# A change to a kernel

A Trainium2 kernel in raw Bass. Each change is traced through the code before it is run; then its result is given, and at the end why.

## The inputs

From the reference program:

~~~python
kernel_name = 'mk_seq_preln_d2_jaxref_r8_26b24a'
~~~

The reference program's inputs, by name, type and shape:

~~~text
L0_attn_x: float32 [2, 1024, 128]
L0_attn_ln_scale: float32 [128]
L0_attn_ln_bias: float32 [128]
L0_attn_Wq: float32 [128, 1024]
L0_attn_Wkv: float32 [128, 512]
L0_attn_qn_scale: float32 [64]
L0_attn_qn_bias: float32 [64]
L0_attn_kn_scale: float32 [64]
L0_attn_kn_bias: float32 [64]
L0_attn_Wout: float32 [1024, 128]
L0_ffn_W1: float32 [8, 128, 512]
L0_ffn_b1: float32 [8, 512]
L0_ffn_W2: float32 [8, 512, 128]
L0_ffn_b2: float32 [8, 128]
L0_ffn_Wr: float32 [128, 8]
L0_ffn_br: float32 [8]
L0_ffn_gamma: float32 [128]
L0_ffn_beta: float32 [128]
L1_attn_key_in: float32 [256, 4, 128]
L1_attn_value_in: float32 [256, 4, 128]
L1_attn_ln_g: float32 [128]
L1_attn_ln_b: float32 [128]
L1_attn_Wu: float32 [256, 128]
L1_attn_bu: float32 [256]
L1_attn_Wv: float32 [256, 128]
L1_attn_bv: float32 [256]
L1_attn_Wb: float32 [128, 128]
L1_attn_bb: float32 [128]
L1_attn_qqw: float32 [128]
L1_attn_qqb: float32 [128]
L1_attn_qkw: float32 [128]
L1_attn_qkb: float32 [128]
L1_attn_lqw: float32 [128]
L1_attn_lqb: float32 [128]
L1_attn_lkw: float32 [128]
L1_attn_lkb: float32 [128]
L1_attn_Wo: float32 [128, 256]
L1_attn_bo: float32 [128]
L1_attn_w_rel: float32 [127]
L1_ffn_w_gate: int32 [384, 128]
L1_ffn_w_up: int32 [384, 128]
L1_ffn_w_down: int32 [128, 384]
~~~

## The kernel

This version passes the check below. Parts that the changes do not touch are left out, as marked.

~~~python
from contextlib import ExitStack
import numpy as np
import concourse.bass as bass
from concourse import mybir
F32 = mybir.dt.float32
F32R = mybir.dt.float32r
I32 = mybir.dt.int32
U32 = mybir.dt.uint32
ALU = mybir.AluOpType
ACT = mybir.ActivationFunctionType
AX_X = mybir.AxisListType.X
P = 128
BATCH, SEQ, DIM = 2, 1024, 128
TILES = SEQ // P
HEADS, GROUPS, DH = 16, 4, 64
INNER, KV = HEADS * DH, GROUPS * DH
# ... lines 17 to 20 left out
EH, S = 256, 128
UVB = 2 * EH + S
CHUNK = 64
HID1 = 384
HT = HID1 // P
SCALE1 = 1.0 / 127.0
LN_EPS, ATT_EPS = 1e-5, 1e-6
TURNED = HEADS // 2 + GROUPS
UNITS = 4
BLOCKS = HEADS // 2 * TILES // 2
BODY = 4
BODIES = BLOCKS // BODY
# ... lines 33 to 38 stand in the diff
CHUNKS = BATCH * TILES // T
PAIRED = [0, 2, 1, 3]
LNS = 4 * CHUNKS
W_UVB, W_O, W_GATE, W_UP, W_DOWN, W_TILES = 0, 5, 7, 10, 13, 16
def column(v):
    return v.rearrange("(p a) -> p a", a=1)
def row(v):
    return v.rearrange("(a n) -> a n", a=1)
def everywhere(v, parts=P):
    return v.partition_broadcast(parts)
def over_last(t, n):
    return t.unsqueeze(2).broadcast_to([t.shape[0], t.shape[1], n])
def over_mid(t, m):
    return t.unsqueeze(1).broadcast_to([t.shape[0], m, t.shape[1]])
def build(nc, a, turn, out):
    with ExitStack() as ctx:
        def sb(name, shape, dt=F32, where=ctx):
            return where.enter_context(nc.sbuf_tensor(name, shape, dt))
        def sem(name):
            return ctx.enter_context(nc.semaphore(name))
        psum = ctx.enter_context(nc.psum_tensor("psum", [P, 4096], F32))
        x = sb("x", [P, BATCH, TILES, DIM])
        xv = [a["L0_attn_x"][b].rearrange("(p j) d -> p j d", j=TILES) for b in range(BATCH)]
        ident = sb("ident", [P, P])
        wt = sb("wt", [P, W_TILES * P])
        gamma = sb("gamma", [P, DIM])
        beta = sb("beta", [P, DIM])
# ... lines 66 to 76 left out
        first_layer(nc, a, xv, x, ident, wt, psum, sb, sem, shared)
        rest(nc, a, x, ident, wt, psum, sb, sem, out, shared, turn)
def first_layer(nc, a, xv, x, ident, wt, psum, sb, sem, c):
    with ExitStack() as own:
        def mine(name, shape, dt=F32):
            return sb(name, shape, dt, own)
        wqkv = mine("wqkv", [P, QKV])
        wmean = mine("wmean", [P, NORMED])
        wout = mine("wout", [P, HEADS // 2, DIM])
# ... lines 86 to 92 left out
        qh = mine("qh", [P, HEADS // 2, SEQ], F32R)
        ql = mine("ql", [P, HEADS // 2, SEQ], F32R)
        kh = mine("kh", [P, GROUPS, SEQ], F32R)
        kl = mine("kl", [P, GROUPS, SEQ], F32R)
        vb = mine("vb", [P, GROUPS, TILES, DH])
        qs = [mine(f"qs{i}", [P, UNITS, P], F32R) for i in range(BODY)]
        qm = [mine(f"qm{i}", [P, UNITS, P], F32R) for i in range(BODY)]
        kg = mine("kg", [P, SEQ], F32R)
        kgl = mine("kgl", [P, SEQ], F32R)
        vg = mine("vg", [P, TILES, DH])
        PT = TILES * 2 * QB
        space = mine("space", [P, 12 * SEQ])
        pt = [space[:, i * PT:(i + 1) * PT].rearrange("p (k q) -> p k q", k=TILES) for i in range(2)]
        work = space[:, 2 * PT:]
        acc = [work[:, i * 2 * QB:(i + 1) * 2 * QB] for i in range(2)]
        ot = [work[:, (4 + i) * QB:(5 + i) * QB] for i in range(2)]
# ... lines 109 to 115 stand in the diff
        spaces = []
        for size in (NORMED * DH, SEQ, TURNED * P, TURNED * P, TURNED * P, NORMED * DH, NORMED * DH):
            spaces.append(space[:, at:at + size])
            at += size
        hsq = spaces[0]
        xnt = spaces[1]
        qn = spaces[2][:, 0:INNER].rearrange("p (h d) -> p h d", d=DH)
        kn = spaces[2][:, INNER:].rearrange("p (g t d) -> p g t d", t=2, d=DH)
        t1 = [t.rearrange("p (h q) -> p h q", q=P) for t in spaces[3:5]]
        qk_raw = spaces[5:7]
        cen = [space[:, (3 + i) * SEQ:(4 + i) * SEQ].rearrange("p (j d) -> p j d", d=DIM) for i in range(BATCH)]
        sq = [space[:, (5 + i) * SEQ:(6 + i) * SEQ] for i in range(BATCH)]
# ... lines 128 to 136 left out
        dve_step = sem("dve_step")
# ... lines 138 to 145 left out
        xnt_made = sem("xnt_made")
# ... lines 147 to 156 left out
        v_made = sem("v_made")
# ... lines 158 to 165 left out
        q_in = [sem(f"q_in{i}") for i in range(BODY)]
        k_in = [sem(f"k_in{i}") for i in range(4)]
        v_in = [sem(f"v_in{i}") for i in range(4)]
        scored = sem("scored")
        max_made = sem("max_made")
        max_turned = sem("max_turned")
        max_placed = sem("max_placed")
        key_scored = sem("key_scored")
        exp_made = sem("exp_made")
        pool_added = sem("pool_added")
        late_added = sem("late_added")
        pv_made = sem("pv_made")
        sums_made = sem("sums_made")
        rinv_made = sem("rinv_made")
        ot_made = sem("ot_made")
        y_made = sem("y_made")
# ... lines 182 to 188 left out
                 (c["rel"][:, 2:3], everywhere(a["L1_attn_w_rel"][CHUNK - 1:CHUNK]))]
        biases = [a["L1_attn_bu"][0:P], a["L1_attn_bu"][P:EH], a["L1_attn_bv"][0:P], a["L1_attn_bv"][P:EH], a["L1_attn_bb"]]
        small += [(c["uvb_bias"][:, e:e + 1], column(v)) for e, v in enumerate(biases)]
        small += [(c["qk_cols"][:, n:n + 1], column(a[f"L1_attn_{v}"])) for n, v in enumerate(("qqw", "qkw", "qqb", "qkb"))]
        mine_small = [(aln_s[:, :], column(a["L0_attn_ln_scale"])), (aln_b[:, :], column(a["L0_attn_ln_bias"])),
                      (wout[:, :, :], a["L0_attn_Wout"].rearrange("(h p) d -> p h d", p=P))]
        for half in range(2):
            rows = slice(half * DH, (half + 1) * DH)
# ... lines 197 to 204 stand in the diff
        def exists(beta, part, back):
            return {"first": beta >= back, "mid": True, "last": beta < back}[part]
        block = own.enter_context(nc.Block())
        @block.sync
        def _(sp):
            sp.dma_start(x[:, 0], xv[0]).then_inc(x_in[0], 16)
            sp.dma_start(x[:, 1], xv[1]).then_inc(x_in[1], 16)
# ... lines 212 to 217 left out
            with sp.Fori(0, BATCH) as b:
                def load_q(i, beta, wait=True):
                    n = BODY * i + beta
                    to = beta % BODY
                    if wait:
                        sp.wait_ge(key_scored, (b * BLOCKS + n - BODY + 1) * TILES)
                    at = bass.ds(n * QB, QB)
                    for h in range(2):
                        rows, cols = slice(h * DH, (h + 1) * DH), slice(2 * h, 2 * h + 2)
                        high = qh[rows, :, :].bitcast(F32).rearrange("p h q -> p (h q)")[:, at]
                        low = ql[rows, :, :].bitcast(F32).rearrange("p h q -> p (h q)")[:, at]
                        for dst, src in ((qs[to][0:DH, cols, :], high), (qs[to][DH:P, cols, :], low), (qm[to][0:DH, cols, :], high)):
                            sp.dma_start(dst.rearrange("p u q -> p (u q)").bitcast(F32), src).then_inc(q_in[to], 16)
                def load_k(i, quarter, wait=True):
                    if wait:
                        sp.wait_ge(key_scored, (b * BLOCKS + BODY * i - 1) * TILES + 2 * quarter + 2)
                    at = slice(quarter * QB, (quarter + 1) * QB)
                    sp.dma_start(kg[:, at].bitcast(F32), kh[:, :, at].bitcast(F32)[:, bass.ds(i // 2, 1), :].rearrange("p g k -> p (g k)")).then_inc(k_in[quarter], 16)
                    sp.dma_start(kgl[0:KR, at].bitcast(F32), kl[0:KR, :, at].bitcast(F32)[:, bass.ds(i // 2, 1), :].rearrange("p g k -> p (g k)")).then_inc(k_in[quarter], 16)
                def load_v(i, quarter, wait=True):
                    if wait:
                        sp.wait_ge(pv_made, (b * BLOCKS + BODY * i - 1) * TILES + 2 * quarter + 2)
                    at = slice(2 * quarter, 2 * quarter + 2)
                    sp.dma_start(vg[:, at, :], vb[:, i // 2, at, :]).then_inc(v_in[quarter], 16)
                def body(i, last):
# ... lines 243 to 252 stand in the diff
                for t in range(4):
                    for made in (keys_low_made, v_made):
                        sp.wait_ge(made, TILES * b + 2 * t + 2)
                    load_k(0, t, wait=False)
                    load_v(0, t, wait=False)
                    for made in (high_made, low_made):
                        sp.wait_ge(made, TILES * b + 2 * t + 2)
# ... lines 260 to 262 left out
                with sp.Fori(1, BODIES - 1) as i:
                    body(i, last=False)
                body(BODIES - 1, last=True)
        @block.gpsimd
        def _(pool):
            pool.memset(ident[:, :], 0.0).then_inc(pool_step, 1)
            pool.memset(c["ones_square"][:, :], 1.0).then_inc(pool_step, 1)
            pool.wait_ge(pool_step, 1)
            pool.affine_select(out=ident[:, :], in_=ident[:, :], compare_op=ALU.not_equal, fill=1.0, base=0,
                               pattern=[[-1, P]], channel_multiplier=1).then_inc(ident_made, 1)
            pool.wait_ge(ident_made, 1)
            pool.memset(kl[DH:KR, :, :].bitcast(F32), 1.0).then_inc(pool_step, 1)
            pool.wait_ge(pool_step, 3)
            with pool.Fori(0, BATCH) as b:
                def high(j):
                    at = slice(j * P, (j + 1) * P)
                    pool.wait_ge(t1_keys_made, TILES * b + j + 1)
                    pool.sem_inc(pool_step, 1)
                    pool.tensor_scalar(kh[:, :, at], t1[j % 2][:, HEADS // 2:, :], 1.0, 0.0, ALU.mult, ALU.add)\
                        .then_inc(keys_high_made, 1)
                    pool.wait_ge(keys_high_made, TILES * b + j + 1)
                    pool.tensor_tensor(kl[0:DH, :, at], t1[j % 2][0:DH, HEADS // 2:, :], kh[0:DH, :, at].bitcast(F32),
# ... lines 285 to 287 left out
                    pool.tensor_scalar(qh[:, :, at], t1[j % 2][:, 0:HEADS // 2, :], 1.0, 0.0, ALU.mult, ALU.add)\
                        .then_inc(high_made, 1)
                for j in range(TILES):
                    pool.wait_ge(kn_made, TILES * b + j + 1)
                    pool.sem_inc(pool_step, 1)
                    pool.tensor_scalar(kn[:, :, 1, :], kn[:, :, 0, :], 1.0, 0.0, ALU.mult, ALU.add).then_inc(twin_made, 1)
# ... lines 294 to 296 left out
                def slot(i, beta, part):
                    if not exists(beta, part, 1):
                        return
                    m = b * BLOCKS + BODY * i + beta - 1
                    par = (beta - 1) % 2
                    for kt in range(1, TILES if part != "last" else LATE):
                        pool.wait_ge(exp_made, m * TILES + kt + 1)
                        if kt == 1:
                            if exists(beta, part, 3):
                                pool.wait_ge(sums_made, m - 1)
                        else:
                            pool.wait_ge(pool_added, m * (TILES - 1) + kt - 1)
                        pool.tensor_tensor(acc[par], pt[par][:, 0, :] if kt == 1 else acc[par], pt[par][:, kt, :], ALU.add)\
                            .then_inc(pool_added, 1)
                for beta in range(BODY):
                    slot(0, beta, "first")
                with pool.Fori(1, BODIES) as i:
                    for beta in range(BODY):
                        slot(i, beta, "mid")
                slot(BODIES, 0, "last")
        @block.tensor
        def _(pe):
            pe.wait_ge(ident_made, 1)
            for b in range(BATCH):
                pe.wait_ge(xn_made, b + 1)
                for j in range(TILES):
                    last = pe.transpose(psum[:, b * SEQ + j * P:b * SEQ + (j + 1) * P], cen[b][:, j, :], ident[:, :])
# ... lines 324 to 326 left out
            for t in range(W_TILES):
                last = pe.transpose(psum[:, 2 * SEQ + t * P:2 * SEQ + (t + 1) * P], raw[:, t * P:(t + 1) * P], ident[:, :])
# ... lines 329 to 331 left out
            with pe.Fori(0, BATCH) as b:
                def project(j):
                    if j:
                        pe.wait_ge(raw_made, TILES * b + j)
                        pe.wait_ge(v_made, TILES * b + j)
# ... lines 337 to 344 left out
                pe.wait_ge(x_added, FIRST + b * BLOCKS)
                for j in range(TILES):
                    if j + 2 < TILES:
                        project(j + 2)
                    pe.wait_ge(qn_made, TILES * b + j + 1)
                    if j:
                        pe.wait_ge(t1_made, TILES * b + j)
                    pe.wait_ge(twin_made, TILES * b + j + 1)
                    for h in range(TURNED):
                        last = pe.transpose(qnt[:, h * P:(h + 1) * P], spaces[2][:, h * P:(h + 1) * P], ident[:, :])
# ... lines 355 to 398 stand in the diff
                        for h in range(2):
# ... lines 400 to 440 stand in the diff
            act.dma_start(raw[:, 0:2 * P].rearrange("p (t d) -> p t d", t=2), a["L1_attn_Wu"].rearrange("(t p) d -> p t d", p=P)).then_inc(r_in, 16)
            act.dma_start(raw[:, 2 * P:4 * P].rearrange("p (t d) -> p t d", t=2), a["L1_attn_Wv"].rearrange("(t p) d -> p t d", p=P)).then_inc(r_in, 16)
            act.dma_start(raw[:, 4 * P:5 * P], a["L1_attn_Wb"]).then_inc(r_in, 16)
            act.dma_start(raw[:, W_O * P:W_GATE * P], a["L1_attn_Wo"]).then_inc(r_in, 16)
            act.dma_start(rawi[:, 0:HID1].rearrange("p (t d) -> p t d", t=HT), a["L1_ffn_w_gate"].rearrange("(t p) d -> p t d", p=P)).then_inc(r_in, 16)
            act.dma_start(rawi[:, HID1:2 * HID1].rearrange("p (t d) -> p t d", t=HT), a["L1_ffn_w_up"].rearrange("(t p) d -> p t d", p=P)).then_inc(r_in, 16)
            act.dma_start(rawi[:, 2 * HID1:3 * HID1], a["L1_ffn_w_down"]).then_inc(r_in, 16)
# ... lines 448 to 454 left out
            for b in range(BATCH):
                act.wait_ge(xn_turned, b + 1)
                act.activation((xnt, xkeep)[b], psum[:, b * SEQ:(b + 1) * SEQ], ACT.Identity, bias=aln_b[:, 0:1], scale=aln_s[:, 0:1])\
                   .then_inc((xnt_made, keep_made)[b], 1)
            act.wait_ge(w_turned, 1)
            act.activation(wt[:, 0:SEQ], psum[:, 2 * SEQ:3 * SEQ], ACT.Copy)
            act.activation(wt[:, SEQ:2 * SEQ], psum[:, 3 * SEQ:4 * SEQ], ACT.Copy).then_inc(w_kept, 1)
            with act.Fori(0, BATCH) as b:
                def scale(j):
                    act.wait_ge(qn_turned, TILES * b + j + 1)
                    if j >= 2:
                        act.wait_ge(high_made, TILES * b + j - 1)
                        act.wait_ge(low_made, TILES * b + j - 1)
                        act.wait_ge(keys_low_made, TILES * b + j - 1)
                    act.activation(t1[j % 2][:, HEADS // 2:, :].rearrange("p h q -> p (h q)"), qnt[:, HEADS // 2 * P:], ACT.Identity,
                                   bias=qk_o[:, 1:2], scale=qk_s[:, 1:2]).then_inc(t1_keys_made, 1)
                    act.activation(t1[j % 2][:, 0:HEADS // 2, :].rearrange("p h q -> p (h q)"), qnt[:, 0:HEADS // 2 * P], ACT.Identity,
                                   bias=qk_o[:, 0:1], scale=qk_s[:, 0:1]).then_inc(t1_made, 1)
                def out_of_psum(j):
# ... lines 474 to 476 left out
                    act.activation(qk_raw[j % 2], qkv[:, 0:NORMED * DH], ACT.Copy).then_inc(raw_made, 1)
                    act.activation(vb[:, :, j, :], qkv[:, NORMED * DH:QKV].rearrange("p (g d) -> p g d", d=DH), ACT.Copy).then_inc(v_made, 1)
                out_of_psum(0)
                for j in range(TILES):
# ... lines 481 to 485 left out
                    act.activation(hst[:, 1, :], hst[:, 0, :], ACT.Sqrt, bias=eps[:, 0:1], scale=1.0 / DH).then_inc(hroot_made, 1)
                    if j:
                        scale(j - 1)
                scale(TILES - 1)
                def slot(i, beta, part):
                    if not exists(beta, part, 1):
                        return
                    m = b * BLOCKS + BODY * i + beta - 1
                    par = (beta - 1) % 2
                    for kt in range(TILES):
                        act.wait_ge(key_scored, m * TILES + kt + 1)
                        if exists(beta, part, 3):
# ... lines 498 to 504 stand in the diff
                    for beta in range(BODY):
                        slot(i, beta, "mid")
                slot(BODIES, 0, "last")
# ... lines 508 to 515 stand in the diff
                dve.tensor_reduce(st[:, b, 0, :], xb, AX_X, ALU.add).then_inc(dve_step, 1)
                dve.wait_ge(dve_step, steps + 1)
                dve.tensor_scalar(st[:, b, 0, :], st[:, b, 0, :], 1.0 / DIM, None, ALU.mult).then_inc(dve_step, 1)
                dve.wait_ge(dve_step, steps + 2)
                dve.tensor_tensor(cen[b], xb, over_last(st[:, b, 0, :], DIM), ALU.subtract).then_inc(cen_made, 1)
                steps += 2
            for b in range(BATCH):
                dve.wait_ge(sq_made, b + 1)
                dve.tensor_reduce(st[:, b, 1, :], sq[b].rearrange("p (j d) -> p j d", d=DIM), AX_X, ALU.add).then_inc(dve_step, 1)
                steps += 1
                dve.wait_ge(dve_step, steps)
                dve.tensor_scalar(st[:, b, 1, :], st[:, b, 1, :], (1.0 + ATT_EPS) / DIM, ATT_EPS * LN_EPS, ALU.mult, ALU.add).then_inc(var_made, 1)
            for b in range(BATCH):
                dve.wait_ge(root_made, b + 1)
                dve.reciprocal(st[:, b, 3, :], st[:, b, 2, :]).then_inc(dve_step, 1)
                steps += 1
                dve.wait_ge(dve_step, steps)
                dve.tensor_tensor(cen[b], cen[b], over_last(st[:, b, 3, :], DIM), ALU.mult).then_inc(xn_made, 1)
            dve.wait_ge(r_in, 16 * N_RAW)
            dve.tensor_scalar(raw[:, W_GATE * P:], rawi[:, :], SCALE1, None, ALU.mult).then_inc(w_float, 1)
            dve.wait_ge(w_in, 32)
            heads = wqkv[:, 0:NORMED * DH].rearrange("p (h d) -> p h d", d=DH)
            dve.tensor_reduce(wmean[:, :], heads, AX_X, ALU.add).then_inc(dve_step, 1)
            dve.wait_ge(dve_step, steps + 1)
            dve.tensor_scalar(wmean[:, :], wmean[:, :], 1.0 / DH, None, ALU.mult).then_inc(dve_step, 1)
            dve.wait_ge(dve_step, steps + 2)
            dve.tensor_tensor(heads, heads, over_last(wmean[:, :], DH), ALU.subtract).then_inc(w_centred, 1)
            dve.wait_ge(c_in, 16 * N_SMALL)
            dve.tensor_scalar(qk_s[:, 0:1], qk_s[:, 0:1], DH ** -0.5, None, ALU.mult).then_inc(dve_step, 1)
            dve.tensor_scalar(qk_o[:, 0:1], qk_o[:, 0:1], DH ** -0.5, None, ALU.mult).then_inc(dve_step, 1)
            dve.wait_ge(shared_in, 16 * len(small))
            dve.wait_ge(keep_made, 1)
            with dve.Fori(0, BATCH) as b:
# ... lines 549 to 552 left out
                for j in range(TILES):
                    n = TILES * b + j
                    dve.wait_ge(hsq_made, n + 1)
                    dve.tensor_reduce(hst[:, 0, :], hsq.rearrange("p (h d) -> p h d", d=DH), AX_X, ALU.add)\
                       .then_inc(hsum, 1)
                    dve.wait_ge(hroot_made, n + 1)
                    dve.reciprocal(hst[:, 2, :], hst[:, 1, :]).then_inc(hinv_made, 1)
                    dve.wait_ge(hinv_made, n + 1)
                    if j:
                        dve.wait_ge(qn_turned, n)
                    dve.wait_ge(raw_made, n + 1)
                    heads_raw = qk_raw[j % 2].rearrange("p (h d) -> p h d", d=DH)
                    dve.tensor_tensor(kn[:, :, 0, :], heads_raw[:, HEADS:, :], over_last(hst[:, 2, HEADS:], DH), ALU.mult).then_inc(kn_made, 1)
                    dve.tensor_tensor(qn, heads_raw[:, 0:HEADS, :], over_last(hst[:, 2, 0:HEADS], DH), ALU.mult).then_inc(qn_made, 1)
                    if j >= 2:
                        low(j - 2)
# ... lines 569 to 606 stand in the diff
                    slot(0, beta, "first")
                with dve.Fori(1, BODIES) as i:
                    for beta in range(BODY):
# ... lines 610 to 615 stand in the diff
                    dve.wait_ge(exp_made, m * TILES + kt + 1)
                    if kt > LATE + 1:
                        dve.wait_ge(late_added, b * (TILES - LATE - 2) + kt - LATE - 1)
                    if kt == TILES - 1:
# ... lines 620 to 626 stand in the diff
    with ExitStack() as own:
        def mine(name, shape, dt=F32):
            return sb(name, shape, dt, own)
        stats = mine("stats", [P, LNS, T, 6])
        mv = mine("mv", [P, LNS, T, 2])
        inv = mine("inv", [P, LNS, 2, T])
        minus = mine("minus", [P, CHUNKS, T])
        half_power = mine("half_power", [P, 2 * T])
# ... lines 635 to 667 left out
        exp_made = sem("exp2_made")
# ... lines 669 to 710 left out
        def wide(m):
            return psum[:, (m % 4) * CW:(m % 4 + 1) * CW]
        def by_token(m):
            return psum[:, (4 + m % 2) * CW:(5 + m % 2) * CW]
        def other(m):
            return psum[:, (6 + m % 2) * CW:(7 + m % 2) * CW]
        FIRST_IN = CHUNKS * UP
        FIRST_PAIR = FIRST_IN + CHUNKS * IN
        def wait_wide(pe, m):
# ... lines 720 to 724 left out
            elif m < FIRST_PAIR:
# ... lines 726 to 731 left out
        OTHER = ([("rows", n) for n in range(8)]
# ... lines 733 to 735 left out
        def wait_other(pe, m):
# ... lines 737 to 741 left out
            elif kind == "turned_q":
# ... lines 743 to 765 left out
        def _(pool):
# ... lines 767 to 769 left out
            def root(k, both=False):
                roots[0] += 1
                pool.wait_ge(var_made, roots[0])
                flat = inv[:, k, 0:2 if both else 1, :].rearrange("p s t -> p (s t)")
                pool.tensor_tensor(flat, flat, half_power[:, 0:2 * T if both else T], ALU.pow).then_inc(inv_made, 1)
            def shortcut(ch):
# ... lines 776 to 778 left out
                pool.tensor_tensor(minus[:, ch, :], mv[:, k, :, 0], inv[:, k, 0, :], ALU.mult).then_inc(pool_step, 1)
                pool.tensor_tensor(xb[:, ch, :, :], xc(ch), over_mid(bo[:, :], T), ALU.add).then_inc(pool_step, 1)
                pool.wait_ge(pool_step, 1 + 4 * ch + 2)
                pool.tensor_scalar(minus[:, ch, :], minus[:, ch, :], -1.0, 0.0, ALU.mult, ALU.add).then_inc(pool_step, 1)
                pool.wait_ge(pool_step, 1 + 4 * ch + 3)
                for t in range(T):
                    last = pool.tensor_scalar(yb[:, t, :], xc(ch)[:, t, :], inv[:, k, 0, t:t + 1], minus[:, ch, t:t + 1], ALU.mult, ALU.add)
                last.then_inc(pool_step, 1)
                pool.wait_ge(pool_step, 1 + 4 * ch + 4)
                pool.tensor_tensor(xb[:, ch, :, :], xb[:, ch, :, :], yb[:, :, :], ALU.add).then_inc(short_made, 1)
            def products(h):
# ... lines 790 to 792 left out
                for n, (l, m) in ((1, (1, 0)), (2, (1, 1))):
                    last = pool.tensor_tensor(vu[:, n, :, :], uvb[:, 2 * m + h, 2:4, :], uvb[:, 2 * l + h, 0:2, :], ALU.mult)
# ... lines 795 to 797 left out
            for ch in range(CHUNKS):
                pool.tensor_tensor(xb[:, ch, :, :], xc(ch), over_mid(beta[:, :], T), ALU.add).then_inc(beta_added, 1)
            for ch in range(CHUNKS):
                root(CHUNKS + ch)
                root(2 * CHUNKS + ch, both=True)
# ... lines 803 to 810 left out
        def _(pe):
# ... lines 812 to 816 left out
            def turn(n, ch):
                pe.wait_ge(rows_made, n + 1)
                at = next_other()
                for t in range(T):
                    last = pe.transpose(at[:, t * P:(t + 1) * P], y0[:, ch, t, :], ident[:, :])
# ... lines 822 to 939 left out
        def _(act):
            def keep(n, ch, scale=None, bias=None, total=None):
                act.wait_ge(rows_turned, n + 1)
                at = other(OTHER.index(("rows", n)))
                if scale is None:
                    act.activation(turned[:, ch, :], at, ACT.Copy, **({} if total is None else dict(accum_out=total))).then_inc(rows_kept, 1)
                else:
                    act.activation(turned[:, ch, :], at, ACT.Identity, bias=bias, scale=scale).then_inc(rows_kept, 1)
# ... lines 948 to 962 left out
            def relus(h):
                for i, n in enumerate((0, 2, 1)):
# ... lines 965 to 967 left out
                    act.activation(kern[:, n, :], other(OTHER.index(("dots", 4 * h + i + 1))), ACT.Relu, bias=c["rel"][:, n:n + 1],
                                   scale=1.0 / CHUNK).then_inc(relu_made, 1)
# ... lines 970 to 977 left out
            for b in range(BATCH):
# ... lines 979 to 981 left out
                act.activation(router[:, b, 2, :], router[:, b, 1, :], ACT.Exp, accum_out=wv[:, b, 2:3]).then_inc(exp_made, 1)
                act.wait_ge(shifted, 2 * b + 2)
                act.activation(router[:, b, 6, 0:1], router[:, b, 5, 0:1], ACT.Exp).then_inc(exp_w, 1)
# ... lines 985 to 1005 left out
        def _(dve):
            steps = [0]
            def link(ins):
                steps[0] += 1
                ins.then_inc(step, 1)
                dve.wait_ge(step, steps[0])
            def moments(k, rows, eps, outer=0.0):
# ... lines 1013 to 1018 left out
                last = dve.tensor_scalar(inv[:, k, 0, :], mv[:, k, :, 1], eps, None, ALU.add)
                if outer:
                    last = dve.tensor_scalar(inv[:, k, 1, :], mv[:, k, :, 1], 1.0 + outer, outer * eps, ALU.mult, ALU.add)
                last.then_inc(var_made, 1)
            def normalise(k, rows, ch, which=0):
                dve.wait_ge(inv_made, k + 1)
                for t in range(T):
                    last = dve.tensor_scalar(y0[:, ch, t, :], rows[:, t, :], mv[:, k, t, 0:1], inv[:, k, which, t:t + 1], ALU.subtract, ALU.mult)
                last.then_inc(rows_made, 1)
            def route(b):
                r = router[:, b, :, :]
                dve.wait_ge(logits_made, b + 1)
                link(dve.scalar_tensor_tensor(out=r[:, 0, :], in0=by_token(b)[0:1, 0:EXPERTS], scalar=1.0 / SEQ, in1=br[:, :],
                                              op0=ALU.mult, op1=ALU.add))
                link(dve.tensor_reduce(wv[:, b, 3:4], r[:, 0, :], AX_X, ALU.max))
                dve.tensor_scalar(r[:, 1, :], r[:, 0, :], wv[:, b, 3:4], None, ALU.subtract).then_inc(shifted, 1)
                dve.wait_ge(exp_made, b + 1)
                link(dve.reciprocal(wv[:, b, 2:3], wv[:, b, 2:3]))
                link(dve.tensor_scalar(r[:, 3, :], r[:, 2, :], wv[:, b, 2:3], None, ALU.mult))
# ... lines 1038 to 1041 left out
                link(dve.tensor_scalar(r[:, 6, 1:2], r[:, 6, 0:1], 1.0, None, ALU.add))
                link(dve.reciprocal(wv[:, b, 0:1], r[:, 6, 1:2]))
                dve.tensor_tensor(wv[:, b, 1:2], wv[:, b, 0:1], r[:, 6, 0:1], ALU.mult).then_inc(wv_made, 1)
            def weigh(b):
# ... lines 1046 to 1049 left out
                for k in range(TOP):
                    dve.tensor_scalar(w2s[:, b, k, :, :], w2s[:, b, k, :, :], wb[:, b, k:k + 1], None, ALU.mult)
                link(dve.tensor_scalar(b2w[:, b, 0, :], b2s[:, b, 0, :], wv[:, b, 0:1], None, ALU.mult))
                dve.scalar_tensor_tensor(out=b2w[:, b, 1, :], in0=b2s[:, b, 1, :], scalar=wv[:, b, 1:2], in1=b2w[:, b, 0, :],
                                         op0=ALU.mult, op1=ALU.add).then_inc(w2_scaled, 1)
            def after_ffn(ch):
# ... lines 1056 to 1058 left out
                dve.tensor_tensor(y, by_token(ch).rearrange("p (t d) -> p t d", d=DIM), y, ALU.add).then_inc(token_out, 1)
                dve.wait_ge(token_out, ch + 1)
                moments(k, y, LN_EPS)
                for t in range(T):
                    last = dve.scalar_tensor_tensor(out=y[:, t, :], in0=y[:, t, :], scalar=mv[:, k, t, 0:1], in1=gamma[:, :],
                                                    op0=ALU.subtract, op1=ALU.mult)
# ... lines 1065 to 1067 left out
                for t in range(T):
                    last = dve.scalar_tensor_tensor(out=xc(ch)[:, t, :], in0=y[:, t, :], scalar=inv[:, k, 0, t:t + 1], in1=xb[:, ch, t, :],
                                                    op0=ALU.mult, op1=ALU.add)
# ... lines 1071 to 1075 left out
                for t in range(T):
                    last = dve.tensor_scalar(y[:, t, :], xc(ch)[:, t, :], mv[:, k, t, 0:1], inv[:, k, 1, t:t + 1], ALU.subtract, ALU.mult)
                last.then_inc(rows_made, 1)
            def gau_heads(h):
# ... lines 1080 to 1082 left out
                for l, n in ((1, 0), (0, 1), (0, 0), (1, 1)):
                    last = dve.tensor_scalar(heads[:, l, n, :], uvb[:, 2 * l + h, IN - 1, :], c["qk_cols"][:, n:n + 1],
                                             c["qk_cols"][:, 2 + n:3 + n], ALU.mult, ALU.add)
                last.then_inc(heads_made, 1)
            def gau_same(h):
                dve.wait_ge(heads_made, h + 1)
                dve.tensor_tensor(prod[:, 0, :], heads[:, 0, 0, :], heads[:, 0, 1, :], ALU.mult).then_inc(prod_made, 1)
                dve.tensor_tensor(prod[:, 2, :], heads[:, 1, 0, :], heads[:, 1, 1, :], ALU.mult).then_inc(prod_made, 1)
            def gau_cross(h):
                dve.wait_ge(turned_q, h + 1)
                dve.tensor_tensor(prod[:, 1, :], other(OTHER.index(("turned_q", 4 * h))), heads[:, 0, 1, :], ALU.mult).then_inc(prod_made, 1)
                link(dve.tensor_tensor(vu[:, 0, :, :], uvb[:, h, 2:4, :], uvb[:, h, 0:2, :], ALU.mult))
            def gau_mix(h, between=lambda k: None):
# ... lines 1096 to 1099 left out
                dve.tensor_tensor(mix[:, 0, :, :], vu[:, 0, :, :], over_mid(kern[:, 0, :], 2), ALU.mult)
                between(0)
                dve.tensor_tensor(vu[:, 1, :, :], vu[:, 1, :, :], over_mid(kern[:, 1, :], 2), ALU.mult)
                between(1)
                link(dve.tensor_tensor(vu[:, 2, :, :], vu[:, 2, :, :], over_mid(kern[:, 2, :], 2), ALU.mult))
                dve.tensor_tensor(mix[:, 1, :, :], vu[:, 1, :, :], vu[:, 2, :, :], ALU.add).then_inc(mix_made, 1)
                between(2)
            def add_gau(n):
# ... lines 1108 to 1110 left out
                dve.tensor_tensor(xc(ch), by_token(n).rearrange("p (t d) -> p t d", d=DIM), xb[:, ch, :, :], ALU.add).then_inc(token_out, 1)
# ... lines 1112 to 1115 left out
            def gate_times_up(n, k):
# ... lines 1117 to 1119 left out
                dve.tensor_tensor(hid1[n % 2][:, k, :], wide(FIRST_PAIR + 2 * (n * HT + k) + 1), gate[n % 2][:, k, :], ALU.mult)\
# ... lines 1121 to 1124 left out
            def final(n):
                dve.wait_ge(down_made, n + 1)
                dve.tensor_tensor(xc(PAIRED[n]), by_token(n).rearrange("p (t d) -> p t d", d=DIM), xc(PAIRED[n]), ALU.add)\
# ... lines 1128 to 1140 left out
            for ch in range(CHUNKS):
# ... lines 1142 to 1144 left out
                dve.tensor_tensor(y, y, over_mid(by_token(ch // 2)[:, 2 * P:3 * P], T), ALU.add).then_inc(b2_added, 1)
# ... lines 1146 to 1173 left out
_OUTS = [((BATCH, SEQ, DIM), "float32")]
def turn_of_position_1():
    half = S // 2
    angle = np.float32(10000.0) ** (-np.arange(half, dtype=np.float32) / np.float32(half))
    cos, sin = np.cos(angle), np.sin(angle)
    turn = np.zeros((S, S), np.float32)
    at = np.arange(half)
    turn[at, at] = turn[at + half, at + half] = cos
    turn[at, at + half] = -sin
    turn[at + half, at] = sin
# ... lines 1184 to 1200 left out
~~~

## The check

Each version is built for the chip and then run in the instruction-level simulator with its race detector on. The run must end, and the outputs must be finite and agree with the reference within bounds. A version can fail by a data race, a semaphore race, a deadlock, NaN or inf, wrong values, a read of memory that it has not written, or a refusal by the build. The simulator fills memory that was never written with NaN and refuses most reads of bytes that still belong to an earlier tile. The race detector takes semaphore waits and drains, with what follows from them, as order. Queue order serves between TensorE's matmuls and transposes, except in the row-tile case below; on another engine it does not order a compute instruction's write after an earlier compute instruction's read, whatever the distance. It also counts as data races, when nothing orders them, two engines on one PSUM bank and 32-partition quadrant, reads included; two matmuls from different row tiles of one tiling mode into one bank and quadrant; and two Pool instructions in which different Q7 cores both read or both write the same 16 partitions, the cores being counted from each operand's start partition. A wait on an engine's compute instruction covers its earlier compute instructions. Most reads of SBUF or PSUM bytes last written under another tensor's name are refused, padding included.

## Change 1, to the kernel above

~~~diff
--- before.py
+++ after.py
@@ -33,6 +33,7 @@
 QB = 2 * P
 KR = DH + UNITS
 LATE = 5
+HALF = TILES // 2
 FIRST = 1
 T = 4
 CW = T * P
@@ -109,7 +110,7 @@
         rinv = work[:, 6 * QB:7 * QB]
         late = work[:, 7 * QB:9 * QB]
         xkeep = space[:, 11 * SEQ:]
-        nmx = mine("nmx", [P, UNITS])
+        nmx = [work[:, 9 * QB + i * DH:9 * QB + (i + 1) * DH] for i in range(2)]
         raw = space[:, 7 * SEQ:9 * SEQ]
         rawi = space[:, 9 * SEQ:9 * SEQ + (W_TILES - W_GATE) * P].bitcast(I32)
         at = 0
@@ -197,8 +198,8 @@
             mine_small += [(qk_s[rows, 0:1], column(a["L0_attn_qn_scale"])), (qk_s[rows, 1:2], column(a["L0_attn_kn_scale"])),
                            (qk_o[rows, 0:1], column(a["L0_attn_qn_bias"])), (qk_o[rows, 1:2], column(a["L0_attn_kn_bias"]))]
         N_RAW, N_SMALL = 7, len(mine_small)
-        scores = [psum[:, SEQ * i:SEQ * (i + 1)] for i in range(2)]
-        key_scores = [psum[:, 2 * SEQ + 512 * i:2 * SEQ + 512 * (i + 1)] for i in range(2)]
+        scores = psum[:, 0:SEQ]
+        key_scores = [psum[:, SEQ + 512 * i:SEQ + 512 * (i + 1)] for i in range(HALF)]
         outp = [psum[:, 3 * SEQ + 512 * i:3 * SEQ + 512 * (i + 1)] for i in range(2)]
         qkv = psum[:, 0:QKV]
         qnt = psum[:, QKV:QKV + TURNED * P]
@@ -243,10 +244,9 @@
                     load_q(i, 2)
                     for quarter in range(4):
                         load_k(i, quarter)
-                        if quarter:
-                            load_v(i, quarter - 1)
                     load_q(i, 3)
-                    load_v(i, 3)
+                    for quarter in range(4):
+                        load_v(i, quarter)
                     if not last:
                         load_q(i, 4)
                         load_q(i, 5)
@@ -355,44 +355,42 @@
                     last.then_inc(qn_turned, 1)
                 pe.wait_ge(t1_made, TILES * b + TILES)
                 pe.wait_ge(keys_high_made, TILES * b + TILES)
+                pe.wait_ge(v_made, TILES * b + TILES)
                 def unit_scores(i, beta, part, u):
                     n = b * BLOCKS + BODY * i + beta
                     if u == 0:
                         pe.wait_ge(q_in[beta], 96 * (b * BODIES + i + 1))
-                        if not (part == "first" and beta == 0):
-                            pe.wait_ge(max_placed, n)
-                    if not (part == "first" and beta == 0 and u < 2):
-                        pe.wait_ge(max_made, n * UNITS + u - 1)
+                    if not (part == "first" and beta == 0 and u == 0):
+                        pe.wait_ge(max_made, n * UNITS + u)
                     for half in range(2):
                         cols = slice(half * 512, half * 512 + 512)
-                        last = pe.matmul(scores[u % 2][:, cols], qs[beta][:, u, :], kh[:, i // 2, cols], start=True, stop=True)
+                        last = pe.matmul(scores[:, cols], qs[beta][:, u, :], kh[:, i // 2, cols], start=True, stop=True)
                     last.then_inc(scored, 1)
-                def tile_scores(i, beta, part, kt):
-                    m, to = b * BLOCKS + BODY * i + beta - 1, (beta - 1) % BODY
+                def tile_scores(i, beta, part, back, kt):
+                    m, to = b * BLOCKS + BODY * i + beta - back, (beta - back) % BODY
                     if kt == 0:
                         pe.wait_ge(max_placed, m + 1)
                     if kt % 2 == 0:
-                        pe.wait_ge(k_in[kt // 2], 32 * (b * BODIES + (i if beta else i - 1) + 1))
-                    if not (part == "first" and beta == 1 and kt < 2):
-                        pe.wait_ge(exp_made, m * TILES + kt - 1)
+                        pe.wait_ge(k_in[kt // 2], 32 * (b * BODIES + (i if beta >= back else i - 1) + 1))
+                    if not (part == "first" and beta == 1 and kt < HALF):
+                        pe.wait_ge(exp_made, m * TILES + kt - HALF + 1)
                     keys = slice(kt * P, (kt + 1) * P)
-                    pe.matmul(key_scores[kt % 2], kg[:, keys], qs[to][:, :, :].rearrange("p u q -> p (u q)"), start=True, stop=False)
-                    pe.matmul(key_scores[kt % 2], kgl[0:KR, keys], qm[to][0:KR, :, :].rearrange("p u q -> p (u q)"),
+                    pe.matmul(key_scores[kt % HALF], kg[:, keys], qs[to][:, :, :].rearrange("p u q -> p (u q)"), start=True, stop=False)
+                    pe.matmul(key_scores[kt % HALF], kgl[0:KR, keys], qm[to][0:KR, :, :].rearrange("p u q -> p (u q)"),
                               start=False, stop=True).then_inc(key_scored, 1)
-                def tile_values(i, beta, part, back, kt):
-                    m, par = b * BLOCKS + BODY * i + beta - back, (beta - back) % 2
-                    if not exists(beta, part, 1) or (part == "first" and beta == 1):
-                        pe.wait_ge(exp_made, m * TILES + kt + 1)
+                def tile_values(i, beta, part, kt):
+                    m, par = b * BLOCKS + BODY * i + beta - 2, beta % 2
+                    pe.wait_ge(exp_made, m * TILES + kt + 1)
                     if kt % 2 == 0:
-                        pe.wait_ge(v_in[kt // 2], 16 * (b * BODIES + (i if beta >= back else i - 1) + 1))
-                    if kt == 0 and exists(beta, part, 3):
+                        pe.wait_ge(v_in[kt // 2], 16 * (b * BODIES + (i if beta >= 2 else i - 1) + 1))
+                    if kt == 0 and exists(beta, part, 4):
                         pe.wait_ge(x_added, FIRST + m - 1)
                     for h in range(2):
                         last = pe.matmul(outp[par][h * DH:(h + 1) * DH, 0:QB], vg[:, kt, :], pt[par][:, kt, h * QB:(h + 1) * QB],
                                          start=(kt == 0), stop=(kt == TILES - 1))
                     last.then_inc(pv_made, 1)
                 def sums(i, beta, part):
-                    m, par = b * BLOCKS + BODY * i + beta - 2, (beta - 2) % 2
+                    m, par = b * BLOCKS + BODY * i + beta - 2, beta % 2
                     pe.wait_ge(pool_added, (m + 1) * (TILES - 1))
                     terms = [acc[par]] + ([late] if part == "last" and beta == 1 else [])
                     for k, term in enumerate(terms):
@@ -400,41 +398,46 @@
                             last = pe.matmul(outp[par][h * DH:(h + 1) * DH, QB:2 * QB], c["ones_square"][:, 0:DH],
                                              term[:, h * QB:(h + 1) * QB], start=(k == 0), stop=(k == len(terms) - 1))
                     last.then_inc(sums_made, 1)
-                def turn_maxima(i, beta):
-                    pe.wait_ge(max_made, (b * BLOCKS + BODY * i + beta + 1) * UNITS)
-                    pe.matmul(scores[0][DH:KR, 0:P], nmx[:, :], ident[:, :], start=True, stop=True).then_inc(max_turned, 1)
+                def turn_maxima(i, beta, part):
+                    n = b * BLOCKS + BODY * i + beta
+                    pe.wait_ge(max_made, n * UNITS)
+                    if exists(beta, part, 2):
+                        pe.wait_ge(exp_made, (n - 2) * TILES + HALF + 1)
+                    pe.matmul(key_scores[0][DH:P, 0:P], nmx[(beta - 1) % 2][:, :], ident[:, :], start=True, stop=True)\
+                      .then_inc(max_turned, 1)
                 def project_out(i, beta):
-                    m, par = b * BLOCKS + BODY * i + beta - 2, (beta - 2) % 2
+                    m, par = b * BLOCKS + BODY * i + beta - 3, (beta - 3) % 2
                     pe.wait_ge(ot_made, m + 1)
                     for t in range(2):
                         last = pe.matmul(outp[par][:, QB + t * P:QB + (t + 1) * P], ot[par][:, t * P:(t + 1) * P],
-                                         wout[:, (i if beta >= 2 else i - 1), :], start=True, stop=True)
+                                         wout[:, (i if beta >= 3 else i - 1), :], start=True, stop=True)
                     last.then_inc(y_made, 1)
                 def slot(i, beta, part):
-                    for pair in range(TILES // 2):
-                        both = (2 * pair, 2 * pair + 1)
-                        if part != "last" and pair < UNITS // 2:
-                            for u in both:
-                                unit_scores(i, beta, part, u)
-                        if exists(beta, part, 1):
-                            for kt in both:
-                                tile_scores(i, beta, part, kt)
-                        back = 1 if pair else 2
+                    for half in range(2):
+                        back = 1 if half else 2
+                        tiles = range(0, HALF) if half else range(HALF, TILES)
+                        if part != "last":
+                            unit_scores(i, beta, part, 2 * half)
                         if exists(beta, part, back):
-                            for kt in both:
-                                tile_values(i, beta, part, back, (kt - 2) % TILES)
-                        if pair == 1 and exists(beta, part, 2):
-                            sums(i, beta, part)
-                        if pair == 2 and part != "last":
-                            turn_maxima(i, beta)
-                        if pair == 3 and exists(beta, part, 2):
-                            project_out(i, beta)
+                            for kt in tiles:
+                                tile_scores(i, beta, part, back, kt)
+                        if part != "last":
+                            unit_scores(i, beta, part, 2 * half + 1)
+                        if half == 0 and exists(beta, part, 1):
+                            turn_maxima(i, beta, part)
+                        if exists(beta, part, 2):
+                            for kt in range(half * HALF, (half + 1) * HALF):
+                                tile_values(i, beta, part, kt)
+                    if exists(beta, part, 2):
+                        sums(i, beta, part)
+                    if exists(beta, part, 3):
+                        project_out(i, beta)
                 for beta in range(BODY):
                     slot(0, beta, "first")
                 with pe.Fori(1, BODIES) as i:
                     for beta in range(BODY):
                         slot(i, beta, "mid")
-                for beta in range(2):
+                for beta in range(3):
                     slot(BODIES, beta, "last")
         @block.scalar
         def _(act):
@@ -498,7 +501,7 @@
                             if kt == 0:
                                 act.wait_ge(pool_added, (m - 1) * (TILES - 1))
                             act.wait_ge(pv_made, (m - 2) * TILES + kt + 1)
-                        act.activation(pt[par][:, kt, :], key_scores[kt % 2], ACT.Exp).then_inc(exp_made, 1)
+                        act.activation(pt[par][:, kt, :], key_scores[kt % HALF], ACT.Exp).then_inc(exp_made, 1)
                 for beta in range(BODY):
                     slot(0, beta, "first")
                 with act.Fori(1, BODIES) as i:
@@ -508,8 +511,11 @@
         @block.vector
         def _(dve):
             dve.memset(eps[:, :], ATT_EPS)
+            for i in range(2):
+                dve.memset(nmx[i][:, :], 0.0).then_inc(dve_step, 1)
             dve.sem_inc(x_added, FIRST)
-            steps = 0
+            steps = 2
+            dve.wait_ge(dve_step, steps)
             for b in range(BATCH):
                 xb = x[:, b, :, :]
                 dve.wait_ge(x_in[b], 16)
@@ -569,38 +575,45 @@
                 low(TILES - 2)
                 def slot(i, beta, part):
                     n = b * BLOCKS + BODY * i + beta
-                    def add(m, par):
+                    def largest(u):
+                        dve.wait_ge(scored, n * UNITS + u + 1)
+                        dve.tensor_reduce(nmx[beta % 2][:, u:u + 1], scores, AX_X, ALU.max, negate=True).then_inc(max_made, 1)
+                    def add():
+                        m, par = n - 4, beta % 2
                         dve.wait_ge(y_made, m + 1)
                         dve.wait_ge(x_added, FIRST + m)
-                        c_at = (beta - 3) % BODY
-                        at = x[:, b, 2 * c_at:2 * c_at + 2, :]
+                        at = x[:, b, 2 * beta:2 * beta + 2, :]
                         dve.tensor_tensor(at, at, outp[par][:, QB:2 * QB].rearrange("p (t d) -> p t d", d=DIM), ALU.add)\
                            .then_inc(x_added, 1)
+                    def invert(t):
+                        m, par = n - 3, (beta - 3) % 2
+                        if t == 0:
+                            dve.wait_ge(sums_made, m + 1)
+                        dve.reciprocal(rinv[:, t * P:(t + 1) * P], outp[par][:, QB + t * P:QB + (t + 1) * P]).then_inc(rinv_made, 1)
+                    def place():
+                        dve.wait_ge(max_turned, n)
+                        dve.tensor_tensor(qm[(beta - 1) % BODY][DH:KR, :, :], over_mid(key_scores[0][DH:KR, 0:P], UNITS),
+                                          over_last(ident[DH:KR, DH:KR], P), ALU.mult).then_inc(max_placed, 1)
+                    def scale():
+                        m, par = n - 3, (beta - 3) % 2
+                        dve.wait_ge(rinv_made, 2 * (m + 1))
+                        dve.tensor_tensor(ot[par], outp[par][:, 0:QB], rinv, ALU.mult).then_inc(ot_made, 1)
+                    if exists(beta, part, 4):
+                        add()
                     if part != "last":
-                        for u in range(UNITS):
-                            dve.wait_ge(scored, n * UNITS + u + 1)
-                            if u == 0 and not (part == "first" and beta == 0):
-                                dve.wait_ge(max_turned, n)
-                            dve.tensor_reduce(nmx[:, u:u + 1], scores[u % 2], AX_X, ALU.max, negate=True).then_inc(max_made, 1)
-                            if u == 1 and exists(beta, part, 3):
-                                add(n - 3, (beta - 3) % 2)
-                    elif exists(beta, part, 3):
-                        add(n - 3, (beta - 3) % 2)
-                    if exists(beta, part, 2):
-                        m, par = n - 2, (beta - 2) % 2
-                        dve.wait_ge(sums_made, m + 1)
-                        dve.reciprocal(rinv, outp[par][:, QB:2 * QB]).then_inc(rinv_made, 1)
-                    if exists(beta, part, 2):
-                        m, par = n - 2, (beta - 2) % 2
-                        dve.wait_ge(rinv_made, m + 1)
-                        dve.wait_ge(pv_made, (m + 1) * TILES)
-                        if exists(beta, part, 4):
-                            dve.wait_ge(y_made, m - 1)
-                        dve.tensor_tensor(ot[par], outp[par][:, 0:QB], rinv, ALU.mult).then_inc(ot_made, 1)
+                        largest(0)
+                    if exists(beta, part, 3):
+                        invert(0)
                     if part != "last":
-                        dve.wait_ge(max_turned, n + 1)
-                        dve.tensor_tensor(qm[beta][DH:KR, :, :], over_mid(scores[0][DH:KR, 0:P], UNITS),
-                                          over_last(ident[DH:KR, DH:KR], P), ALU.mult).then_inc(max_placed, 1)
+                        largest(1)
+                    if exists(beta, part, 1):
+                        place()
+                    if exists(beta, part, 3):
+                        invert(1)
+                        scale()
+                    if part != "last":
+                        largest(2)
+                        largest(3)
                 slot(0, 0, "first")
                 low(TILES - 1)
                 for beta in range(1, BODY):
@@ -610,6 +623,7 @@
                         slot(i, beta, "mid")
                 slot(BODIES, 0, "last")
                 dve.tensor_copy(xnt, xkeep).then_inc(xnt_made, 1)
+                slot(BODIES, 1, "last")
                 m = (b + 1) * BLOCKS - 1
                 tiles = pt[(BLOCKS - 1) % 2]
                 for kt in range(LATE + 1, TILES):
@@ -620,7 +634,7 @@
                         dve.wait_ge(pool_added, m * (TILES - 1) + LATE - 1)
                     dve.tensor_tensor(late, tiles[:, LATE, :] if kt == LATE + 1 else late, tiles[:, kt, :], ALU.add)\
                        .then_inc(*((late_added, 1) if kt < TILES - 1 else (pool_added, TILES - LATE)))
-                for beta in (1, 2):
+                for beta in (2, 3):
                     slot(BODIES, beta, "last")
 def rest(nc, a, x, ident, wt, psum, sb, sem, out, c, turn):
     gamma, beta, bo, ones, br, wr = c["gamma"], c["beta"], c["bo"], c["ones_square"], c["br"], c["wr"]
~~~

### Trace

1. The hunks in order.
 - `HALF = TILES // 2` is 4.
 - `nmx` becomes two 64-column pieces of `work`, both inside `space`.
 - `scores` shrinks to one buffer, PSUM columns 0..1023 (banks 0-1). `key_scores` grows to four banks, columns 1024..3071 (banks 2-5). `outp` stays in banks 6-7.
 - SP: the `load_v` calls move after `load_q(i, 3)`.
 - PE: a `v_made` wait is added. `unit_scores`, `tile_scores`, `tile_values`, `sums`, `turn_maxima`, `project_out` and `slot` are rewritten; the projection lags 3 blocks, and there are 3 closing slots.
 - ACT: `key_scores[kt % HALF]`.
 - DVE: memsets of `nmx` on `dve_step`, `steps = 2`; a new `slot` with add at lag 4, invert and scale at lag 3, place at lag 1.
 - DVE tail: `slot(BODIES, 1, "last")` is added after `tensor_copy(xnt, xkeep)`, and the final loop is `(2, 3)`.

2. Does `nmx` share bytes with anything live? PT = 8*2*256 = 4096, so `work` starts at `space` column 8192. 9*QB = 2304, so the pieces are columns 10496..10623. `late` ends at 10495. `rawi` covers 9216..10367. The `spaces` list sums to 1280+1024+3*1536+2*1280 = 9472. `xkeep` starts at 11264. Nothing overlaps, so columns 4..63 of each piece keep the zero from `dve.memset(nmx[i][:, :], 0.0)`. That write comes before the full 64-column read in `turn_maxima`, under the same tensor name.

3. Is the wider turn legal? The output `key_scores[0][DH:P, 0:P]` has 64 partitions starting at 64, K is 128 and N is 128, which fits one bank. The DVE then reads partitions 64..67 from PSUM with `ident[DH:KR, DH:KR]` from SBUF: one PSUM input only.

4. `dve_step`: two memsets bring it to 2, and `dve.wait_ge(dve_step, steps)` with `steps = 2` meets exactly that. Later printed waits are relative to `steps`, so they shift together.

5. Scores: `unit_scores` waits `max_made` at `n * UNITS + u`, which means every earlier reduction over the single buffer has finished. The DVE reads only after `scored`. Banks 0-1 are ordered both ways.

6. Key banks: tile kt of block m waits `exp_made` at m*8+kt-3, so the exp of the tile four places earlier has read the same bank. Turning block n-1 into `key_scores[0]` first waits `(n - 2) * TILES + HALF + 1`, the exp of tile 4 of block n-2, the last user. Tile 0 of n-1 then waits `max_placed`, so the DVE's read in `place()` is over.

7. `outp`: in slot n the values and sums of block n-2 go to `outp[n % 2]`; the `x_added` wait of FIRST+m-1 with m = n-2 means `add` of n-4 is done. The DVE inverts and scales n-3 from the other bank after `sums_made`, and `project_out` of n-3 waits `ot_made`. The bank order holds. Adds run m = 0..27 in the mid slots and 28..31 in the closing slots, 32 per batch, agreeing with BLOCKS = 32.

8. SP order: `load_k` quarters 2 and 3 wait for tiles 4..7 of block 4i-1, which run in slot 4i+1's first half; block 4i needs those quarters only in slot 4i+2. `load_v` waits `pv_made` of block 4i-1, made in slot 4i+1, and is needed in slot 4i+2. No cycle appears.

9. `nmx[beta % 2]` is written again two slots later. Between them lies `place()`, whose `max_turned` wait means the PE has read it.

10. Now the DVE tail. The copy writes `xnt = spaces[1]`, columns 1280..2303 of `space`. `pt[0]` is columns 0..4095 with 512 per tile, so the copy covers parts of tiles 2 (1024..1535) and 4 (2048..2559) and all of tile 3. Which block last lives in `pt[0]`? With 32 blocks, number 30 is even and uses `pt[0]`; block 31 uses `pt[1]`. For batch 0, slot(BODIES, 0) is n = 32.

11. Does anything make the copy wait until block 30's readers finish? Before the change the DVE's closing slot 0 handled m = n - 2 = 30: `dve.wait_ge(sums_made, m + 1)` asked for 31, and `dve.wait_ge(pv_made, (m + 1) * TILES)` for 248. Both removed waits lay between block 30's reads and the copy.

12. In the new closing slot 0 the DVE waits are as follows.
 - `add()`: m = 28, `y_made` 29 and `x_added`.
 - `invert(0)`: m = 29, `sums_made` 30, made by the PE in slot 31.
 - `place()`: `max_turned` 32.
 - `scale()`: `rinv_made` 60, the DVE's own.

 The latest of these in PE order is `max_turned` 32. The copy follows with no wait between.

13. PE slot(BODIES, 0) runs, in its first half, tile scores 4..7 of block 30, then `turn_maxima(i, beta, part)`, and only then `tile_values` of block 30 for kt 0..3. The second half does tile scores of block 31 and values kt 4..7 of block 30. So the matmuls on `pt[par][:, kt, ...]` with par 0 and kt 2, 3, 4 all come after the instruction that raises `max_turned`. The DVE may write columns 1280..2303 while, or before, the PE reads them.

14. Could a transitive wait close it? `turn_maxima` had waited `exp_made` at 30*8+5 = 245, so ACT's writes of tiles 0..4 are ordered before the copy. That orders ACT's writes, not the PE's reads. `sums_made` 31, which would cover them, is first waited for in `invert(0)` of `slot(BODIES, 1, "last")`, placed after the copy.

15. Pool has the same exposure: its block 30 adds for kt 2, 3, 4 read `pt[0]` and raise `pool_added`. The DVE has no wait on those before the copy; `sums_made` 30 reaches only block 29's adds. Each engine runs its own stream and meets others only through semaphores, as the Trainium skill's architecture overview states, so no other order exists.

16. Remaining closing slots: slot 1 inverts block 30, the late adds work on `pt[1]` tiles 5..7, and slot 2 inverts block 31 after PE slot 1's sums, which wait for the late adds' `pool_added`. The counts are 4 + 3 = 7, and no cycle forms.

17. Weighing: the build has no evident complaint, and the semaphore counts close. The certain fault is the DVE `tensor_copy(xnt, xkeep)` writing `pt[0]` tiles 2-4 with no order against PE and Pool reads of block 30. It occurs at the end of batch 0 already. The values could also go wrong, but the race detector should report the unordered SBUF access first.

Verdict before the run: it fails with a data race (chance of passing: 3 in 100).

### Result

The version failed with a data race.

~~~text
RaceCondition: Single-core race (core 0)
WRITE(space) without proper synchronization with prior op READ(space) which is Pool instruction #254, but this WRITE is only synchronized with Pool instructions through #252.
Prior Instruction I-918 :  PL TensorTensor wait:S[pool_added]>=R[Pool_tmp_915] out=[dt.float32@space_set+8192:[[12288, 128], [1, 512]]] in=[dt.float32@space_set+8192:[[12288, 128], [1, 512]], dt.float32@space_set+1024:[[12288, 128], [1, 512]]] op=AluOpType.add  update:S[pool_added]++1
Current Instruction I-3241 : DVE TensorCopy out=[dt.float32@space_set+1280:[[12288, 128], [1, 1024]]] in=[dt.float32@space_set+11264:[[12288, 128], [1, 1024]]]  update:S[xnt_made]++1
~~~

## Trying a fix

Steps 11 to 15 already found this fault. Pool I-918, which reads `space` column 1024 (tile 2 of `pt[0]`), is the prior read, instruction #254; DVE I-3241, the copy into columns 1280 to 2303, is synchronized only through Pool #252.

~~~diff
--- before.py
+++ after.py
@@ -623,6 +623,6 @@
                         slot(i, beta, "mid")
                 slot(BODIES, 0, "last")
+                slot(BODIES, 1, "last")
                 dve.tensor_copy(xnt, xkeep).then_inc(xnt_made, 1)
-                slot(BODIES, 1, "last")
                 m = (b + 1) * BLOCKS - 1
                 tiles = pt[(BLOCKS - 1) % 2]
~~~

In closing slot 1, `invert(0)` waits for `sums_made` 31 in batch 0. The PE raises it after block 30's value matmuls and after `pool_added` 217, so the copy follows both engines' reads of `pt[0]`. Nothing that slot 1 waits for needs the new `xnt`, so no cycle appears, and the late adds use only `pt[1]`. The counts stay. The main risk is a second fault at the batch boundary, where left-out projection lines reuse PSUM and `space`. Chance of passing: 86 in 100.

The patched version passed the check.

The run confirms that the reordered closing lines pass the check; the patched version was not run on a chip. The patch cures the fault, since `sums_made` 31 now precedes the copy. It gives up the chance for the copy to run ahead of slot 1's add, invert and scale. A `sums_made` wait placed just before the copy is another possible mend, untested. The forecast's boundary risk, resting on left-out lines, did not show.

## Why change 1 failed

The rule is behind the message: a compute instruction's write must be synchronised with another engine's prior reads of the same bytes. In the kernel before change 1, the DVE's closing slot 0 handled the last block in `pt[0]` and waited for its sums and values, so the copy came after that block's readers. The Trainium skill's architecture overview says that unsynchronised access to one memory is a real hazard, so a result on a chip could be wrong too (not run).

The trace in hindsight. The forecast was right. Steps 11 to 13 decided it, with step 15 adding the Pool side. The message names the Pool add that step 15 covers; the PE reads of step 13 are exposed by the same missing wait but are not named. The result settles that the build accepts the version and that the detector objects at this copy. The patched version, which keeps the rest of change 1, clears the bank, count and cycle doubts of steps 4 to 9 and 16 in the simulator only.

To carry over. When a change alters the lag of a software pipeline's stages, check each one-off write after the loop that reuses a pipeline buffer: recount which block's readers the waits before it now cover, on every reading engine.
